# A change to a kernel

A Trainium2 kernel in raw Bass. Each change is traced through the code before it is run; then its result is given, and at the end why.

## The inputs

From the reference program:

~~~python
kernel_name = 'mk_flamingo_gated_d1_seqx_r8_f49a71'
~~~

The reference program's inputs, by name, type and shape:

~~~text
x: float32 [32, 64, 128]
ctx_1024: float32 [32, 64, 128]
g_xattn: float32 [1]
g_ffn: float32 [1]
L0_xattn_wq: float32 [128, 128]
L0_xattn_bq: float32 [128]
L0_xattn_wk: float32 [128, 128]
L0_xattn_bk: float32 [128]
L0_xattn_wv: float32 [128, 128]
L0_xattn_bv: float32 [128]
L0_xattn_wo: float32 [128, 128]
L0_xattn_bo: float32 [128]
L0_ffn_Wr: float32 [128, 8]
L0_ffn_br: float32 [8]
L0_ffn_Wg: float32 [8, 128, 512]
L0_ffn_Wu: float32 [8, 128, 512]
L0_ffn_Wd: float32 [8, 512, 128]
~~~

## The kernel

This version passes the check below. Parts that the changes do not touch are left out, as marked.

~~~python
from contextlib import ExitStack, contextmanager
import concourse.bass as bass
from concourse import mybir
ALU = mybir.AluOpType
ACT = mybir.ActivationFunctionType
AX = mybir.AxisListType
F32 = mybir.dt.float32
F16 = mybir.dt.float16
BF16 = mybir.dt.bfloat16
I32 = mybir.dt.int32
P = 128
NEG = -1.0e30
EPS = 1.0e-5
class LoopChain:
    def __init__(self, eng, chain, steps, turns):
        self.eng, self.chain, self.steps, self.turns = eng, chain, steps, turns
        self.snap = eng.snap
    @contextmanager
    def Fori(self, start, end):
        with self.eng.Fori(start, end) as i:
            self.chain.turn(i - start, self.steps)
            yield i
        self.chain.end(self.turns)
class Chain:
    def __init__(self, eng, sem):
        self.eng, self.sem, self.base, self.n, self.steps = eng, sem, 0, 0, 0
    def __call__(self, instruction):
        instruction.then_inc(self.sem, 1)
        self.n += 1
        self.eng.wait_ge(self.sem, self.base + self.n)
    def turn(self, i, steps):
        self.start, self.steps = self.n, steps
        self.base = self.eng.snap(i * steps)
    def end(self, turns):
        assert self.n - self.start == self.steps, (self.n - self.start, self.steps)
        self.base, self.n = 0, self.start + self.steps * turns
def flamingo_gated_block(nc, x, ctx_in, g_xattn, g_ffn, wq, bq, wk, bk, wv, bv, wo, bo, Wr, br, Wg, Wu, Wd, out):
    B, T, D = x.shape
    E, _, H = Wg.shape
    HEADS = 16
    HD = D // HEADS
    SCALE = HD ** -0.5
    N = B * T
    NT = N // P
    NQ = NT // 4
    RS4 = 4
    HC = H // P
    K = 2
    FT = (N * K) // P + E - 1
    TRASH = E * N
    XROWS = TRASH + (FT - N * K // P) * P
    R6 = 6
    XW = 2 * D + 2
# ... lines 54 to 57 left out
    with ExitStack() as ctx:
        def sb(name, shape, dt):
            return ctx.enter_context(nc.sbuf_tensor(name, shape, dt))
        def sem(name):
            return ctx.enter_context(nc.semaphore(name))
        def dram(name, shape, dt):
            return nc.dram_tensor(name, shape, dt, kind="Internal").ap()
        parts = dram("parts", [NT, 6, P, P], F16)
        routed = dram("routed", [XROWS, XW], F16)
        expert_out = dram("expert_out", [N * K, D], F32)
        X = sb("X", [P, NT, D], F32)
        C = sb("C", [P, NT, D], F32)
        XN = sb("XN", [P, 2, 4, D], F32)
        xT = sb("xT", [P, 2, 512], F32)
        cT = sb("cT", [P, 2, 512], F32)
        QKX = sb("QKX", [P, 2 * K * 4 * XW], F16)
        QK = QKX[:, 0:4096].rearrange("p (a n h t) -> p a n h t", a=2, n=2, h=2)
# ... lines 75 to 80 left out
        WO = sb("WO", [P, D], F32)
# ... lines 82 to 99 left out
        before = sb("before", [P, P], BF16)
        ones_b = sb("ones_b", [P, P], BF16)
        QE = sb("QE", [P, RS4, 8, 4, 64], F16)
        KS = sb("KS", [P, RS4, 4, P], F16)
        VB = sb("VB", [P, NT, HEADS, 36], F16)
        VR = sb("VR", [P, 2, HEADS * 36], F16)
        VRw = VR[:, :, :].rearrange("p a n -> p (a n)").bitcast(F32).rearrange("p (a n) -> p a n", a=2)
        VBw = VB[:, :, :, :].rearrange("p t h w -> p (t h w)").bitcast(F32)
        MX = sb("MX", [P, 2, 8, 2], F32)
        P32 = sb("P32", [P, 2, 512], F32)
        PH = sb("PH", [P, 2, 1024], F16)
        PL = sb("PL", [P, 2, 1024], F16)
        SM = sb("SM", [P, 8, 18], F32)
        RS = sb("RS", [P, 8, 2], F32)
        YA = sb("YA", [P, NT, D], F32)
        stats = sb("stats", [P, NT, 6], F32)
        mv = sb("mv", [P, NT, 2], F32)
        ve = sb("ve", [P, NT], F32)
# ... lines 118 to 120 left out
        X2 = C
        O = sb("O", [P, 2, D], F32)
        OT = xT[:, 0, 0:2 * P].rearrange("p (a n) -> p a n", a=2)
# ... lines 124 to 127 left out
        XHL = [XHLa[:, 0], XHLa[:, 1], XHLb[:, 0], XHLb[:, 1]]
# ... lines 129 to 141 left out
        runs = sb("runs", [P, E], F32)
        gw = sb("gw", [P, NT, K], F32)
# ... lines 144 to 151 left out
        jbk = sb("jbk", [1, FT], F32)
        tile_row = sb("tile_row", [1, FT + 1], I32)
        tile_base = sb("tile_base", [1, FT + 9], I32)
        fill = sb("fill", [P, 5, XW], F16)
        WS = sb("WS", [P, 2, 3, 512], F32)
        EW = 4 * H + 2 * D * HC
        WE = sb("WE", [P, E * EW], F16)
        XG = sb("XG", [P, R6, XW], F16)
        XGT = sb("XGT", [P, 2, 2, P], F16)
        QEf = QE[:, :, :, :, :].rearrange("p a r g t -> p (a r g t)").bitcast(F32)
        SG = QEf[:, 0:2 * H].rearrange("p (a n) -> p a n", a=2)
        HF = QEf[:, 2 * H:4 * H].rearrange("p (a n) -> p a n", a=2)
        HH = sb("HH", [P, 2, 2, H], F16)
        HT = sb("HT", [P, 2, 2, H], F16)
        YS = sb("YS", [P, R6, D], F32)
        bank = [ctx.enter_context(nc.psum_tensor(f"bank{i}", [P, 512], F32)) for i in range(8)]
        def down_half(e, k):
            w = WE[:, bass.ds(e * EW + 4 * H, 2 * D * HC)]
            return w.rearrange("p (h k n) -> p k h n", h=HC, k=2)[:, k]
# ... lines 171 to 175 left out
        s_pool = sem("s_pool")
# ... lines 177 to 180 left out
        s_fill = sem("s_fill")
# ... lines 182 to 195 left out
        s_lo = sem("s_lo")
# ... lines 197 to 201 left out
        s_shift = sem("s_shift")
        s_st = [sem("s_st0"), sem("s_st1")]
        s_exp = [sem("s_exp0"), sem("s_exp1")]
        s_vr = sem("s_vr")
        s_ph = [sem("s_ph0"), sem("s_ph1")]
        s_pl = [sem("s_pl0"), sem("s_pl1")]
        s_pv = sem("s_pv")
# ... lines 209 to 217 left out
        s_rv = sem("s_rv")
        s_rrs = sem("s_rrs")
# ... lines 220 to 240 left out
        s_ht = sem("s_ht")
        s_htev = sem("s_htev")
        s_y = sem("s_y")
        s_yev = sem("s_yev")
        s_ysent = [sem(f"s_ysent{i}") for i in range(R6)]
        s_ya = [sem(f"s_ya{i}") for i in range(4)]
        s_fin = sem("s_fin")
        s_out = sem("s_out")
        N_CONST = 14
        BATCHES = ((0, 1), (2, 3))
        N_W = 4 + 2 + 6
        block = ctx.enter_context(nc.Block())
        def experts(eng, ffn_step, bases=None):
            load = bases or (lambda first, n, turn: None)
            load(0, 2, 0)
            ffn_step(0, 0, 0, True, False, False)
            ffn_step(1, 1, 0, True, True, False)
            with eng.Fori(0, R6) as turn:
                i = eng.snap(turn * R6)
                load(i, R6 + 2, turn)
                for u in range(2, 2 + R6):
                    ffn_step(i + u, u, i, True, True, True)
            load(FT - 3, 3, R6)
            ffn_step(FT - 1, 2, R6 * R6, "last", True, True)
            ffn_step(FT, 3, R6 * R6, False, True, True)
            ffn_step(FT + 1, 4, R6 * R6, False, False, True)
        def attention(eng, lead, follow):
            def steps(t0, i):
                for u in range(4):
                    if not isinstance(t0, int) or t0 + u + 2 < NT:
                        lead(t0 + u + 2, (u + 2) % 4, i + (u + 2) // 4)
                    follow(t0 + u, u, i)
            lead(0, 0, 0)
            lead(1, 1, 0)
            steps(0, 0)
            with eng.Fori(1, NQ - 1) as i:
                steps(eng.snap(4 * i), i)
            steps(NT - 4, NQ - 1)
        def load_expert(eng, e, par):
            eng.dma_start(WS[:, par, 0, :], Wg[bass.ds(e, 1)].rearrange("o d h -> (o d) h")).then_inc(s_ws[par], 16)
            eng.dma_start(WS[:, par, 1, :], Wu[bass.ds(e, 1)].rearrange("o d h -> (o d) h")).then_inc(s_ws[par], 16)
            eng.dma_start(WS[:, par, 2, :].rearrange("p (c n) -> p c n", c=HC),
                          Wd[bass.ds(e, 1)].rearrange("o (c p) n -> p (o c) n", p=P)).then_inc(s_ws[par], 16)
        OCOL = 288
        xt_bank = [bank[7], bank[7], bank[0], bank[1]]
        lg_bank = [bank[7], bank[2]]
        rk_bank = [bank[7], bank[3]]
        RKC = [8 * E, 0]
        def tiles(quarters):
            return slice(4 * quarters[0], 4 * quarters[-1] + 4)
        YAf = [YA[:, 8 * i:8 * i + 8, :] for i in (0, 1)]
        YAq = [v.rearrange("p (t k) n -> p t (k n)", k=K) for v in YAf]
        YAk = [v.rearrange("p (t k) n -> p t k n", k=K) for v in YAf]
        @block.sync
        def _(sp):
            for n, w in enumerate((wq, wk, wv, wo)):
                sp.dma_start(w_nat[:, n, :], w).then_inc(s_weights, 16)
            for t in range(NQ):
                sp.dma_start(X[:, 4 * t:4 * t + 4, :], x_t[:, 4 * t:4 * t + 4, :]).then_inc(s_x[t], 16)
            for t in range(NQ):
                sp.dma_start(C[:, 4 * t:4 * t + 4, :], c_t[:, 4 * t:4 * t + 4, :]).then_inc(s_c[t], 16)
            def write_parts(t, par):
                sp.wait_ge(s_lo, 3 * t + 2)
                for c, (q_half, k_half) in enumerate(((0, 0), (0, 1), (1, 0))):
                    for n, half in enumerate((q_half, k_half)):
                        sp.dma_start(parts[4 * t:4 * t + 4, 3 * (1 - n) + c].rearrange("t p k -> p t k"),
                                     QK[:, par, n, half, :].rearrange("p (t k) -> p t k", t=4)).then_inc(s_parts[par], 16)
            def load_stack(t, u):
                for r in range(4):
                    rows = slice(32 * r, 32 * r + 24)
                    sp.dma_start(QE[rows, u, :, r, :],
                                 parts_q[bass.ds(t, 1), r].rearrange("t p (a q) -> (t p) a q", q=64)).then_inc(s_stack[u], 16)
                sp.dma_start(KS[:, u, :, :].rearrange("p g k -> p (g k)"),
                             parts_k[bass.ds(t, 1)].rearrange("t r p k -> (t r) p k")).then_inc(s_stack[u], 16)
            sp.wait_ge(s_dconsts, 3)
            write_parts(0, 0)
            sp.wait_ge(s_parts[0], 96)
            for u in range(RS4):
                load_stack(u, u)
                if u + 1 < NQ:
                    write_parts(u + 1, (u + 1) % 2)
            for p_ in (0, 1):
                sp.wait_ge(s_parts[p_], 2 * 96)
            sp.wait_ge(s_consts, N_CONST)
            r_fill = routed.rearrange("(n p m) w -> n p (m w)", p=P, m=5)
            def fill_rows(n):
                sp.dma_start(r_fill[bass.ds(n, 1)].rearrange("o p w -> (o p) w"),
                             fill[:, :, :].rearrange("p m w -> p (m w)")).then_inc(s_fill, 16)
            with sp.Fori(0, NQ - 1) as i:
                for u in range(RS4):
                    sp.wait_ge(s_st[1], 4 * i + u + 1)
                    load_stack(4 * i + u + 4, u)
                    for n in (0, 1):
                        fill_rows(8 * i + (2 * u + n))
            for n in range(8 * (NQ - 1), r_fill.shape[0]):
                fill_rows(n)
            sp.wait_ge(s_fill, 16 * r_fill.shape[0])
            sp.wait_ge(s_sent, 16 * K * NT)
            sp.wait_ge(s_table, 2)
            def load_rows(j, u):
                row = sp.value_load(tile_row[0:1, bass.ds(j, 1)], min_val=0, max_val=XROWS - P)
                sp.dma_start(XG[:, u, :], routed[bass.ds(row, P), :]).then_inc(s_xg[u], 16)
            for j in range(R6):
                load_rows(j, j)
            with sp.Fori(1, 6) as i:
                for u in range(R6):
                    sp.wait_ge(s_ysent[u], i * 16)
                    load_rows(R6 * i + u, u)
            for u in range(FT - 6 * R6):
                sp.wait_ge(s_ysent[u], 6 * 16)
                load_rows(6 * R6 + u, u)
            for u in range(R6):
                sp.wait_ge(s_ysent[u], 16 * (7 if u < FT - 6 * R6 else 6))
            r_out = expert_out[0:N * K, :].rearrange("(t p k) n -> p t (k n)", p=P, k=K)
            for q in range(NQ):
                if q >= 2:
                    sp.wait_ge(s_fin, q - 1)
                sp.dma_start(YAq[q % 2], r_out[:, 4 * q:4 * q + 4, :]).then_inc(s_ya[q], 16)
            for q in range(NQ):
                sp.wait_ge(s_fin, q + 1)
                sp.dma_start(out_t[:, 4 * q:4 * q + 4, :], X2[:, 4 * q:4 * q + 4, :]).then_inc(s_out, 16)
            sp.wait_ge(s_out, 16 * NQ)
        @block.gpsimd
        def _(pool):
            const = Chain(pool, s_consts)
            pool.memset(ident[:, :], 0.0).then_inc(s_pool, 1)
            pool.wait_ge(s_pool, 1)
            def diagonal(t):
                const(pool.affine_select(out=t[:, :], in_=t[:, :], compare_op=ALU.not_equal, fill=1.0,
                                         base=0, pattern=[[-1, P]], channel_multiplier=1))
# ... lines 371 to 376 left out
            pool.memset(shift_m[:, :, :], 0.0)
            pool.memset(before[:, :], 1.0)
            pool.memset(ones_b[:, :], 1.0)
            pool.memset(fill[:, :, :].rearrange("p m w -> p (m w)").bitcast(F32), 0.0).then_inc(s_pool, 1)
            pool.wait_ge(s_pool, 2)
            for t in (ident16, identb):
                diagonal(t)
# ... lines 384 to 399 left out
            const(pool.memset(VB[64:P, :, :, 17:18], 1.0))
            const(pool.iota(eint[:, :], pattern=[[1, E]], channel_multiplier=0))
            const(pool.iota(jint[:, :], pattern=[[1, FT]], channel_multiplier=0))
            const(pool.memset(fill[:, :, 2 * D:XW].bitcast(I32), N * K))
            def low_halves(i, par):
                e = 2 * i + par
                pool.wait_ge(s_wh[par], i + 1)
                g_hi, u_lo = WE[:, bass.ds(e * EW, 2 * H)], WE[:, bass.ds(e * EW + 2 * H, 2 * H)]
                pool.tensor_tensor(u_lo, WS[:, par, 0:2, :].rearrange("p k n -> p (k n)"), g_hi, ALU.subtract)
                pool.tensor_tensor(down_half(e, 1),
                                   WS[:, par, 2, :].rearrange("p (h n) -> p h n", h=HC),
                                   down_half(e, 0),
                                   ALU.subtract).then_inc(s_wl[par], 1)
            def lead(t, u, i):
                if not (isinstance(t, int) and t < 2):
                    pool.wait_ge(s_pv, t - 1)
                pool.tensor_copy(VRw[:, u % 2, :], VBw[:, bass.ds(t * 288, 288)]).then_inc(s_vr, 1)
            def follow(t, u, i):
                if u % 2 and not (isinstance(t, int) and t == NT - 1):
                    low_halves(i, u // 2)
                    if not (isinstance(i, int) and i == NQ - 1):
                        pool.wait_ge(s_wl[u // 2], i + 1)
                        load_expert(pool, 2 * i + u // 2 + 2, u // 2)
            load_expert(pool, 0, 0)
            load_expert(pool, 1, 1)
            pool.wait_ge(s_lo, 3 * NQ)
            for p_ in (0, 1):
                pool.wait_ge(s_parts[p_], 2 * 96)
            ids = Chain(pool, s_ids)
            for q in range(NQ):
                ids(pool.iota(XHL[q][:, :, :, 2 * D:XW].bitcast(I32).rearrange("p k t o -> p k (t o)"),
                              pattern=[[1, K], [K * P, 4]], base=4 * K * P * q, channel_multiplier=K))
            attention(pool, lead, follow)
            pool.wait_ge(s_fill, 16 * 27)
            for n, quarters in enumerate(BATCHES):
                pool.wait_ge(s_pos, n + 1)
                for q in quarters:
# ... lines 437 to 440 left out
                            pool.indirect_dma_start(
                                out=routed[:, :], out_offset=bass.IndirectOffsetOnAxis(ap=pos[:, k, t:t + 1], axis=0),
                                in_=XHL[q][:, k, j, :], in_offset=None).then_inc(s_sent, 16)
                if n == 0:
                    low_halves(NQ - 1, 1)
            last_row = pool.to_reg(N * K - 1)
            def scatter(j, u):
                pool.wait_ge(s_table, 2)
                pool.wait_ge(s_yev, j + 1)
                pool.sem_inc(s_turns, 1)
                pool.indirect_dma_start(
                    out=expert_out[:, :],
                    out_offset=bass.IndirectOffsetOnAxis(ap=XG[:, u, 2 * D:XW].bitcast(I32), axis=0),
                    in_=YS[:, u, :], in_offset=None,
                    bounds_check=last_row, oob_is_err=False).then_inc(s_ysent[u], 16)
            with pool.Fori(0, 6) as i:
                for u in range(R6):
                    scatter(R6 * i + u, u)
            for u in range(FT - 6 * R6):
                scatter(6 * R6 + u, u)
        @block.scalar
        def _(act):
            step = Chain(act, s_act)
            for n, b_dram in enumerate((bq, bk)):
# ... lines 465 to 472 left out
            for wT, b, scale in ((wqT, bank[0], SCALE), (wkT, bank[1], 1.0)):
                act.activation(wT[:, :].rearrange("c (d r g) -> c g r d", d=HD, r=4),
                               b[:, 0:P].rearrange("c (g r d) -> c g r d", d=HD, r=4), ACT.Copy, scale=scale)\
                   .then_inc(s_wev, 1)
            act.activation(wvT[:, :], bank[2][:, 0:P], ACT.Copy).then_inc(s_wev, 1)
            act.activation(woT[:, :], bank[3][:, 0:P], ACT.Copy).then_inc(s_wev, 1)
            act.wait_ge(s_wt, 2)
            act.activation(WO[:, :], bank[4][:, 0:P], ACT.Copy).then_inc(s_wev, 1)
            act.wait_ge(s_weights, 16 * N_W)
            act.activation(tg[:, :], gx[:, :], ACT.Tanh).then_inc(s_tanh, 1)
            def rsqrt(v_ready, n, done, ts):
                act.wait_ge(v_ready, n)
                step(act.activation(lnv[:, ts], ve[:, ts], ACT.Ln))
                act.activation(r0[:, ts], lnv[:, ts], ACT.Exp, scale=-0.5).then_inc(done, 1)
            rsqrt(s_var, 1, s_rs, slice(0, NT))
            act.wait_ge(s_bias, 1)
            for t in range(NQ):
                par = t % 2
                act.wait_ge(s_tr, 2 * t + 1)
                act.activation(cT[:, par, :], bank[1][:, :], ACT.Copy).then_inc(s_trev, 1)
                act.wait_ge(s_tr, 2 * t + 2)
                act.activation(xT[:, par, :], bank[0][:, :], ACT.Copy).then_inc(s_trev, 1)
                if t >= 2:
                    act.wait_ge(s_parts[par], 96)
# ... lines 497 to 507 left out
                v.then_inc(s_hi, 1)
            def output_out(t, u):
                act.wait_ge(s_ot, t + 1)
                turned = bank[6][0:64, P:3 * P].rearrange("p (b r q) -> p r b q", b=2, r=2)
                for r in (0, 1):
                    last = act.activation(OT[64 * r:64 * r + 64, u % 2, :].rearrange("p (b q) -> p b q", b=2),
                                          turned[:, r], ACT.Copy)
                last.then_inc(s_otev, 1)
            def normed_out(q):
                act.wait_ge(s_x2t, q + 1)
                act.activation(XN2T[:, q % 2, :], xt_bank[q][:, :], ACT.Copy).then_inc(s_x2ev, 1)
            def weights_high(i, par):
                act.wait_ge(s_ws[par], 48 * (i + 1))
                act.activation(WE[:, bass.ds((2 * i + par) * EW, 2 * H)],
                               WS[:, par, 0:2, :].rearrange("p k n -> p (k n)"), ACT.Copy)
                act.activation(down_half(2 * i + par, 0),
                               WS[:, par, 2, :].rearrange("p (h n) -> p h n", h=HC), ACT.Copy).then_inc(s_wh[par], 1)
            def shift(u):
                act.activation(shift_m[64:80, u % 2, :], bank[6][0:16, 0:P], ACT.Copy, scale=-1.0).then_inc(s_shift, 1)
            def lead(t, u, i):
                if isinstance(t, int) and t == 1:
                    act.wait_ge(s_mt, 1)
                    shift(0)
            def follow(t, u, i):
                end = t if isinstance(t, int) else 2
                later = end > 0
                if end == NT - 2:
                    normed_out(1)
                for gp in (0, 1):
                    act.wait_ge(s_st[gp], t + 1)
                    if later:
                        act.wait_ge(s_pl[gp], t)
                    act.activation(P32[:, gp, :], bank[2 + gp][:, :], ACT.Exp).then_inc(s_exp[gp], 1)
                    act.wait_ge(s_exp[gp], t + 1)
                    act.activation(PH[:, u % 2, 512 * gp:512 * gp + 512], P32[:, gp, :], ACT.Copy).then_inc(s_ph[gp], 1)
                    if gp == 0 and end >= 2:
                        output_out(t - 2, u)
                if not (isinstance(t, int) and t == NT - 1):
                    shift(u + 1)
                if u % 2 and end != NT - 1:
                    weights_high(i, u // 2)
                if end == NT - 4:
                    rsqrt(s_rv, 1, s_rrs, tiles(BATCHES[0]))
                if end == NT - 3:
                    normed_out(0)
            attention(act, lead, follow)
            output_out(NT - 2, 0)
            output_out(NT - 1, 1)
            weights_high(NQ - 1, 1)
            rsqrt(s_rv, 2, s_rrs, tiles(BATCHES[1]))
            act.wait_ge(s_gin, 1)
            act.activation(m2[:, tiles(BATCHES[0])], m2[:, tiles(BATCHES[0])], ACT.Exp).then_inc(s_gexp, 1)
            for q in BATCHES[1]:
                normed_out(q)
            act.wait_ge(s_gin, 2)
            act.activation(m2[:, tiles(BATCHES[1])], m2[:, tiles(BATCHES[1])], ACT.Exp).then_inc(s_gexp, 1)
            def silu(s, p):
                act.wait_ge(s_gu, s + 1)
                act.activation(SG[:, p, :], bank[p][:, :], ACT.Silu).then_inc(s_silu, 1)
            def high(s, p):
                act.wait_ge(s_h, s + 1)
                act.activation(HH[:, p, 0, :], HF[:, p, :], ACT.Copy).then_inc(s_hh, 1)
            def hidden_out(s, p):
                act.wait_ge(s_ht, s + 2)
                act.activation(HT[:, p, :, :].rearrange("p k n -> p (k n)"), bank[4 + p][:, :].bitcast(F16), ACT.Copy)\
                   .then_inc(s_htev, 1)
            def ffn_step(s, u, i, gu, th, dn):
                if gu:
                    silu(s, u % 2)
                    high(s, u % 2)
                if th:
                    hidden_out(s - 1, (u + 1) % 2)
            experts(act, ffn_step)
        @block.tensor
        def _(pe):
            def mm(o, a, b, start, stop=False):
                return pe.matmul(o, a, b, start=start, stop=stop, skip_group_check=True)
            pe.wait_ge(s_consts, 1)
# ... lines 586 to 594 left out
            pe.wait_ge(s_wev, 4)
            mm(bank[5][:, 0:P], bvb[:, :], woT[:, :], True, True).then_inc(s_wt, 1)
            pe.wait_ge(s_wev, 5)
            pe.wait_ge(s_bias, 1)
            for t in range(NQ):
# ... lines 600 to 609 left out
                if t >= 2:
                    pe.wait_ge(s_lo, 3 * (t - 1))
                pe.wait_ge(s_trev, 2 * t + 1)
                mm(bank[4 + par][:, :], wkT[:, :], cT[:, par, :], True, True).then_inc(s_qkv, 1)
                pe.wait_ge(s_trev, 2 * t + 2)
                mm(bank[2 + par][:, :], wqT[:, :], xT[:, par, :], True, True).then_inc(s_qkv, 1)
                for j in range(4):
                    v = mm(bank[6 + par][:, P * j:P * j + P], cT[:, par, P * j:P * j + P], wvT[:, :], j == 0, True)
                v.then_inc(s_qkv, 1)
            pe.wait_ge(s_consts, N_CONST)
            def turn_output(t, u):
                for b in (0, 1):
                    at = P + P * b
                    tr = pe.transpose(bank[6][0:64, at:at + P], O[:, u % 2, 64 * b:64 * b + 64], ident[:, :])
                tr.then_inc(s_ot, 1)
            def project(t, u):
                pe.wait_ge(s_otev, t + 1)
                mm(bank[4 + u % 2][:, OCOL:OCOL + P], OT[:, u % 2, :], WO[:, :], True, True).then_inc(s_op, 1)
            def turn_normed(q):
                pe.wait_ge(s_xn2, q + 1)
                if q == 1:
                    pe.wait_ge(s_x2ev, q)
                for j in range(4):
                    tr = pe.transpose(xt_bank[q][:, P * j:P * j + P], XN2[:, 4 * q + j, :], ident[:, :])
                tr.then_inc(s_x2t, 1)
            def route(n, q):
                pe.wait_ge(s_x2ev, BATCHES[n][-1] + 1)
                for j in range(4):
                    at = E * (4 * (q % 2) + j)
                    lgm = mm(lg_bank[n][:, at:at + E], XN2T[:, q % 2, P * j:P * j + P], wr_sb[:, :], at == 0, True)
                lgm.then_inc(s_lg, 1)
            def count(n):
                pe.wait_ge(s_oh, n + 1)
                ts = tiles(BATCHES[n])
                end = ts.stop + (ts.stop == NT)
                at = lambda t: RKC[n] + E * (t - ts.start)
                mm(rk_bank[n][:, at(ts.start):at(ts.stop)], before[:, :], ohb[:, ts, :].rearrange("p t e -> p (t e)"), n == 1)
                for i in range(end - 1):
                    first = max(i + 1, ts.start)
                    rk = mm(rk_bank[n][:, at(first):at(end)], ones_b[:, :],
                            ohb[:, i, :].unsqueeze(1).to_broadcast([P, end - first, E]), False, True)
                rk.then_inc(s_rk, 1)
            def max_rows(u):
                pe.transpose(bank[6][0:16, 0:P], MX[:, u % 2, :, :].rearrange("p v b -> p (v b)"), ident[:, :])\
                  .then_inc(s_mt, 1)
            def lead(t, u, i):
                first = isinstance(t, int) and t == 0
                pe.wait_ge(s_stack[u], 80 * (i + 1))
                if not first:
                    pe.wait_ge(s_max, t)
                for b in (0, 1):
                    toks = slice(64 * b, 64 * b + 64)
                    mm(bank[b][:, :], identb[:, :], mask_q[:, :].unsqueeze(1).to_broadcast([P, 8, 64]), True)
                    for rp in (0, 1):
                        for g in range(4):
                            at = 64 * (4 * rp + g)
                            sc = mm(bank[b][:, at:at + 64],
                                    QE[:, u, 2 * g + b, 2 * rp:2 * rp + 2, :].rearrange("p r q -> p (r q)"),
                                    KS[:, u, g, toks], False, True)
                    sc.then_inc(s_sc[b], 1)
                if isinstance(t, int) and t == 1:
                    pe.wait_ge(s_lo, 3 * (NQ - 1))
                    max_rows(0)
            def products(t, u):
                tpar = u % 2
                pe.wait_ge(s_vr, t + 1)
                pe.wait_ge(s_pl[1], t + 1)
                if not (isinstance(t, int) and t < 2):
                    pe.wait_ge(s_x2, t - 1)
                for g in range(4):
                    for r in range(4):
                        r1, at = 64 * (r % 2), 36 * (2 * g + r // 2)
                        col, at_v = 256 * g + 64 * r, 36 * (4 * g + r)
                        mm(bank[4 + tpar][r1:r1 + 64, at:at + 36], PH[:, tpar, col:col + 64], VR[:, tpar, at_v:at_v + 36],
                           g == 0 and r < 2)
                        pv = mm(bank[4 + tpar][r1:r1 + 64, at:at + 18], PL[:, tpar, col:col + 64], VR[:, tpar, at_v:at_v + 18], False, True)
                pv.then_inc(s_pv, 1)
            def follow(t, u, i):
                pe.wait_ge(s_shift, t + 1)
                end = t if isinstance(t, int) else 2
                if end == NT - 2:
                    pe.wait_ge(s_max, NT)
                if end < NT - 1:
                    max_rows(u + 1)
                if end == NT - 2:
                    turn_normed(1)
                if end == 0:
                    pe.wait_ge(s_lo, 3 * NQ)
                for gp in (0, 1):
                    if gp == 1 and end >= 2:
                        pe.wait_ge(s_o, t - 1)
                    for g2 in (0, 1):
                        for rp in (0, 1):
                            at = 256 * g2 + 128 * rp
                            mm(bank[2 + gp][:, at:at + P], shift_w[:, 4 * rp + 2 * gp + g2, :],
                               shift_m[:, u % 2, :], g2 == 0 and rp == 0)
                    if gp == 1 and end >= 2:
                        turn_output(t - 2, u)
                    for g2 in (0, 1):
                        for b in (0, 1):
                            toks = slice(64 * b, 64 * b + 64)
                            st = mm(bank[2 + gp][64 * b:64 * b + 64, 256 * g2:256 * g2 + 256],
                                    KS[:, u, 2 * gp + g2, toks],
                                    QE[:, u, 2 * (2 * gp + g2) + b, :, :].rearrange("p r q -> p (r q)"), False, True)
                    st.then_inc(s_st[gp], 1)
                if end == NT - 1:
                    count(0)
                if end > 0:
                    products(t - 1, u + 3)
                if end >= 2:
                    project(t - 2, u)
                if end == NT - 3:
                    turn_normed(0)
                if end == NT - 2:
                    route(0, 0)
                    route(0, 1)
            attention(pe, lead, follow)
            pe.wait_ge(s_o, NT - 1)
            turn_output(NT - 2, 0)
            products(NT - 1, 1)
            project(NT - 2, 0)
            pe.wait_ge(s_o, NT)
            turn_output(NT - 1, 1)
# ... lines 733 to 738 left out
            def rows_in(u, i, done):
                pe.wait_ge(s_xg[u % R6], arrived[u // R6])
                for k in (0, 1):
                    tr = pe.transpose(bank[6][:, :].bitcast(F16)[:, P * k:P * k + P], XG[:, u % R6, P * k:P * k + P],
                                      ident16[:, :])
                tr.then_inc(done, 1)
            arrived = {}
            base = {}
            def load_bases(first, n, turn):
                for ahead in (0, 1):
                    count = 16 * (turn + 1 + ahead)
                    arrived[ahead] = count if isinstance(turn, int) else pe.snap(count)
                _, values = nc.values_load_multi_w_load_instructions(
                    tile_base[0:1, bass.ds(first, n)], engines=(mybir.EngineType.PE,), min_val=0, max_val=(E - 1) * EW,
                    skip_runtime_bounds_check_because="the table holds min(expert, E - 1) * EW")
                base.update(enumerate(values))
            def gate_up(s, u):
                p = u % 2
                pe.wait_ge(s_xtev, s + 1)
                for n, (half, w) in enumerate(((0, 0), (0, 1), (1, 0))):
                    for gu in (0, 1):
                        g = mm(bank[2 * gu + p][:, :], XGT[:, p, half, :],
                               WE[:, bass.ds(base[u] + (2 * H * w + H * gu), H)], n == 0, n == 2)
                g.then_inc(s_gu, 1)
            def hidden_rows(s, u):
                p = u % 2
                pe.wait_ge(s_hl, s + 2)
                for k in (0, 1):
                    for hc in range(HC):
                        at = H * k + P * hc
                        tr = pe.transpose(bank[4 + p][:, :].bitcast(F16)[:, at:at + P], HH[:, p, k, P * hc:P * hc + P],
                                          ident16[:, :])
                tr.then_inc(s_ht, 1)
            def down(s, u):
                p = u % 2
                pe.wait_ge(s_htev, s + 3)
                for hc in range(HC):
                    at = base[u] + (4 * H + 2 * D * hc)
                    mm(bank[7][:, 0:256], HT[:, p, 0, P * hc:P * hc + P], WE[:, bass.ds(at, 2 * D)], hc == 0)
                    y = mm(bank[7][:, 0:P], HT[:, p, 1, P * hc:P * hc + P], WE[:, bass.ds(at, D)], False, hc == HC - 1)
                y.then_inc(s_y, 1)
            def ffn_step(s, u, i, gu, th, dn):
                if gu:
                    gate_up(s, u)
                if gu and gu != "last":
                    rows_in(u + 1, i, s_xt)
                if th:
                    hidden_rows(s - 1, u - 1)
                if dn and not th:
                    pe.wait_ge(s_yev, FT - 1)
                if dn:
                    down(s - 2, u - 2)
# ... lines 791 to 797 left out
        def _(dve):
# ... lines 799 to 803 left out
            def norm_stats(src, q):
                for t in range(4 * q, 4 * q + 4):
                    last = dve.bn_stats(stats[:, t, :], src[:, t, :])
                step(last)
            def norm_var(ts, ready):
                for t in range(ts.start, ts.stop):
                    last = dve.bn_aggr(mv[:, t, :], stats[:, t, :])
                step(last)
                dve.tensor_scalar(ve[:, ts], mv[:, ts, 1], EPS, None, ALU.add).then_inc(ready, 1)
            def norm_scale(ts, estimate, n):
                dve.wait_ge(estimate, n)
                step(dve.tensor_tensor(nt[:, ts], r0[:, ts], r0[:, ts], ALU.mult))
                step(dve.tensor_tensor(nt[:, ts], nt[:, ts], ve[:, ts], ALU.mult))
                step(dve.tensor_scalar(nt[:, ts], nt[:, ts], -0.5, 1.5, ALU.mult, ALU.add))
                step(dve.tensor_tensor(nt[:, ts], nt[:, ts], r0[:, ts], ALU.mult))
            def norm_apply(dst, src, q, done):
                for j in range(4):
                    t = 4 * q + j
                    last = dve.tensor_scalar(dst[:, j, :], src[:, t, :], mv[:, t, 0:1], nt[:, t:t + 1],
                                             ALU.subtract, ALU.mult)
                last.then_inc(done, 1)
# ... lines 825 to 874 left out
            def after_attention(t, u):
                dve.wait_ge(s_op, t + 1)
                at = bass.ds(t * P, P)
                dve.scalar_tensor_tensor(out=X2f[:, at], in0=bank[4 + u % 2][:, OCOL:OCOL + P],
                                         scalar=tg[:, 0:1], in1=Xf[:, at], op0=ALU.mult, op1=ALU.add).then_inc(s_x2, 1)
                dve.wait_ge(s_x2, t + 1)
                dve.bn_stats(statsf[:, bass.ds(t * 6, 6)], X2f[:, at]).then_inc(s_stats, 1)
            def first_of(oh, vals, top, ts):
                n = ts.stop - ts.start
                b = lambda v: v[:, ts].unsqueeze(2).to_broadcast([P, n, E])
                step(dve.tensor_reduce(top[:, ts], vals[:, ts, :], AX.X, ALU.max))
                step(dve.tensor_tensor(oh[:, ts, :], vals[:, ts, :], b(top), ALU.is_equal))
                step(dve.tensor_tensor(oh[:, ts, :], oh[:, ts, :], tie[:, :].unsqueeze(1).to_broadcast([P, n, E]), ALU.mult))
                step(dve.tensor_reduce(tm[:, ts], oh[:, ts, :], AX.X, ALU.max))
                step(dve.tensor_tensor(oh[:, ts, :], oh[:, ts, :], b(tm), ALU.is_equal))
            def expert_rows(q):
                t4 = tiles((q,))
                step(dve.tensor_copy(XHL[q][:, 0, :, 0:D], XN2[:, t4, :]))
                step(dve.tensor_tensor(XHL[q][:, 0, :, D:2 * D], XN2[:, t4, :], XHL[q][:, 0, :, 0:D], ALU.subtract))
                dve.tensor_copy(XHL[q][:, 1, :, 0:2 * D], XHL[q][:, 0, :, 0:2 * D]).then_inc(s_xhl, 1)
# ... lines 895 to 918 left out
            def gate_weights(n):
                ts = tiles(BATCHES[n])
                dve.wait_ge(s_gexp, n + 1)
                step(dve.tensor_scalar(m1[:, ts], m2[:, ts], 1.0, None, ALU.add))
                step(dve.reciprocal(m1[:, ts], m1[:, ts]))
                step(dve.tensor_scalar(gw[:, ts, 0], m1[:, ts], tg[:, 1:2], None, ALU.mult))
                step(dve.tensor_tensor(gw[:, ts, 1], m2[:, ts], gw[:, ts, 0], ALU.mult))
            def lead(t, u, i):
                for b in (0, 1):
                    dve.wait_ge(s_sc[b], t + 1)
                    last = dve.tensor_reduce(MX[:, u % 2, :, b], bank[b][:, :].rearrange("p (v k) -> p v k", k=64),
                                             AX.X, ALU.max)
                last.then_inc(s_max, 1)
            def normalise(t, u):
                dve.wait_ge(s_pv, t + 1)
                pv = bank[4 + u % 2][:, 0:288].rearrange("p (v w) -> p v w", w=36)
                step(dve.tensor_reduce(SM[:, :, :], pv.rearrange("p v (k w) -> p v w k", k=2), AX.X, ALU.add))
                sm = SM[:, :, :].rearrange("p v (b w) -> p v b w", b=2)
                step(dve.reciprocal(RS[:, :, :], sm[:, :, :, 8]))
                dve.tensor_tensor(O[:, u % 2, :].rearrange("p (b v d) -> p v b d", b=2, d=HD),
                                  sm[:, :, :, 0:8], RS[:, :, :].unsqueeze(3).to_broadcast([P, 8, 2, HD]),
                                  ALU.mult).then_inc(s_o, 1)
            def follow(t, u, i):
                end = t if isinstance(t, int) else 2
                if end == NT - 4:
                    dve.wait_ge(s_stats, tiles(BATCHES[0]).stop)
                    norm_var(tiles(BATCHES[0]), s_rv)
                if end == NT - 3:
                    norm_scale(tiles(BATCHES[0]), s_rrs, 1)
                    norm_apply(XN2[:, 0:4, :], X2, 0, s_xn2)
                if end == NT - 1:
                    dve.wait_ge(s_xn2, 2)
                    expert_rows(0)
                for gp in (0, 1):
                    half = slice(512 * gp, 512 * gp + 512)
                    dve.wait_ge(s_ph[gp], t + 1)
                    dve.tensor_tensor(PL[:, u % 2, half], P32[:, gp, :], PH[:, u % 2, half], ALU.subtract).then_inc(s_pl[gp], 1)
                if end > 0:
                    if end > 1:
                        dve.wait_ge(s_o, t - 1)
                    normalise(t - 1, u + 3)
                if end > 1:
                    after_attention(t - 2, u)
                if end == NT - 3:
                    norm_apply(XN2[:, 4:8, :], X2, 1, s_xn2)
                if end == NT - 2:
                    choose(0)
                if end == NT - 1:
                    places(0)
# ... lines 968 to 999 left out
            dve.scalar_tensor_tensor(out=tile_row[:, 0:FT], in0=jex[:, :], scalar=float(N), in1=jbk[:, :],
                                     op0=ALU.mult, op1=ALU.add).then_inc(s_table, 1)
            dve.tensor_scalar(tile_base[:, 0:FT], jex[:, :], float(E - 1), float(EW), ALU.min, ALU.mult).then_inc(s_table, 1)
            def rows_out(u):
                dve.tensor_copy(XGT[:, u % 2, :, :].rearrange("p k n -> p (k n)"), bank[6][:, :].bitcast(F16)[:, 0:256])\
                   .then_inc(s_xtev, 1)
            def ffn_step(s, u, i, gu, th, dn):
                p = u % 2
                if gu and gu != "last":
                    dve.wait_ge(s_xt, s + 1)
                    rows_out(u + 1)
                if gu:
                    dve.wait_ge(s_silu, s + 1)
                    dve.tensor_tensor(HF[:, p, :], SG[:, p, :], bank[2 + p][:, :], ALU.mult).then_inc(s_h, 1)
                if dn:
                    dve.wait_ge(s_y, s + 1)
                    dve.tensor_reduce(YS[:, (u - 2) % R6, :], bank[7][:, 0:2 * P].rearrange("p (k n) -> p n k", k=2),
                                      AX.X, ALU.add).then_inc(s_yev, 1)
                if gu:
                    dve.wait_ge(s_hh, s + 1)
                    dve.tensor_tensor(HH[:, p, 1, :], HF[:, p, :], HH[:, p, 0, :], ALU.subtract).then_inc(s_hl, 1)
            dve.wait_ge(s_xt0, 1)
            rows_out(0)
            experts(dve, ffn_step)
            for q in range(NQ):
                dve.wait_ge(s_ya[q], 16)
                for k in range(K):
                    for j in range(4):
                        t = 4 * q + j
                        last = dve.scalar_tensor_tensor(out=X2[:, t, :], in0=YAk[q % 2][:, j, k, :],
                                                        scalar=gw[:, t, k:k + 1], in1=X2[:, t, :],
                                                        op0=ALU.mult, op1=ALU.add)
                    if k == 0:
                        step(last)
                last.then_inc(s_fin, 1)
_INS = ['x', 'ctx_1024', 'g_xattn', 'g_ffn', 'L0_xattn_wq', 'L0_xattn_bq', 'L0_xattn_wk', 'L0_xattn_bk', 'L0_xattn_wv',
        'L0_xattn_bv', 'L0_xattn_wo', 'L0_xattn_bo', 'L0_ffn_Wr', 'L0_ffn_br', 'L0_ffn_Wg', 'L0_ffn_Wu', 'L0_ffn_Wd']
def kernel(**inputs):
    import numpy as _np
    import concourse.bacc as _bacc
    from concourse import mybir as _mybir
    from concourse.bass_utils import run_bass_kernel_spmd as _run
    nc = _bacc.Bacc("TRN2", target_bir_lowering=False, num_devices=1)
    arrays, args = {}, []
    for name in _INS:
        a = _np.ascontiguousarray(inputs[name])
        arrays[f"in_{name}_dram"] = a
        args.append(nc.dram_tensor(f"in_{name}_dram", a.shape, _mybir.dt.from_np(a.dtype), kind="ExternalInput").ap())
    shape = inputs["x"].shape
    out = nc.dram_tensor("out_0_dram", shape, _mybir.dt.float32, kind="ExternalOutput").ap()
    flamingo_gated_block(nc, *args, out)
    r = _run(nc, [arrays], core_ids=[0])
    return r.results[0]["out_0_dram"]
~~~

## The check

Each version is built for the chip and then run in the instruction-level simulator with its race detector on. The run must end, and the outputs must be finite and agree with the reference within bounds. A version can fail by a data race, a semaphore race, a deadlock, NaN or inf, wrong values, a read of memory that it has not written, or a refusal by the build. The simulator fills memory that was never written with NaN and refuses most reads of bytes that still belong to an earlier tile.

## Change 1, to the kernel above

~~~diff
--- before.py
+++ after.py
@@ -102,16 +102,17 @@
         QE = sb("QE", [P, RS4, 8, 4, 64], F16)
         KS = sb("KS", [P, RS4, 4, P], F16)
         VB = sb("VB", [P, NT, HEADS, 36], F16)
-        VR = sb("VR", [P, 2, HEADS * 36], F16)
-        VRw = VR[:, :, :].rearrange("p a n -> p (a n)").bitcast(F32).rearrange("p (a n) -> p a n", a=2)
-        VBw = VB[:, :, :, :].rearrange("p t h w -> p (t h w)").bitcast(F32)
+        VW = HEADS * 36
+        VR = sb("VR", [P, 2, VW], F16)
+        VBf = VB[:, :, :, :].rearrange("p t h w -> p (t h w)")
         MX = sb("MX", [P, 2, 8, 2], F32)
         P32 = sb("P32", [P, 2, 512], F32)
         PH = sb("PH", [P, 2, 1024], F16)
         PL = sb("PL", [P, 2, 1024], F16)
         SM = sb("SM", [P, 8, 18], F32)
         RS = sb("RS", [P, 8, 2], F32)
-        YA = sb("YA", [P, NT, D], F32)
+        YA = VB[:, :, :, :].rearrange("p t h w -> p (t h w)")[:, 0:NT * K * D * 2].bitcast(F32)\
+            .rearrange("p (t n) -> p t n", t=NT)
         stats = sb("stats", [P, NT, 6], F32)
         mv = sb("mv", [P, NT, 2], F32)
         ve = sb("ve", [P, NT], F32)
@@ -152,7 +153,7 @@
         jbk = sb("jbk", [1, FT], F32)
         tile_row = sb("tile_row", [1, FT + 1], I32)
         tile_base = sb("tile_base", [1, FT + 9], I32)
-        fill = sb("fill", [P, 5, XW], F16)
+        fill = sb("fill", [P, XW], F16)
         WS = sb("WS", [P, 2, 3, 512], F32)
         EW = 4 * H + 2 * D * HC
         WE = sb("WE", [P, E * EW], F16)
@@ -202,7 +203,6 @@
         s_shift = sem("s_shift")
         s_st = [sem("s_st0"), sem("s_st1")]
         s_exp = [sem("s_exp0"), sem("s_exp1")]
-        s_vr = sem("s_vr")
         s_ph = [sem("s_ph0"), sem("s_ph1")]
         s_pl = [sem("s_pl0"), sem("s_pl1")]
         s_pv = sem("s_pv")
@@ -245,6 +245,8 @@
         s_ysent = [sem(f"s_ysent{i}") for i in range(R6)]
         s_ya = [sem(f"s_ya{i}") for i in range(4)]
         s_fin = sem("s_fin")
+        s_mix = [sem("s_mix0"), sem("s_mix1")]
+        s_finp = sem("s_finp")
         s_out = sem("s_out")
         N_CONST = 14
         BATCHES = ((0, 1), (2, 3))
@@ -288,9 +290,17 @@
         RKC = [8 * E, 0]
         def tiles(quarters):
             return slice(4 * quarters[0], 4 * quarters[-1] + 4)
-        YAf = [YA[:, 8 * i:8 * i + 8, :] for i in (0, 1)]
-        YAq = [v.rearrange("p (t k) n -> p t (k n)", k=K) for v in YAf]
-        YAk = [v.rearrange("p (t k) n -> p t k n", k=K) for v in YAf]
+        def combine(eng, q, half_done, n):
+            eng.wait_ge(s_ya[q], 16)
+            for k in range(K):
+                for t in range(4 * q, 4 * q + 4):
+                    last = eng.scalar_tensor_tensor(out=X2[:, t, :], in0=YA[:, t, D * k:D * k + D],
+                                                    scalar=gw[:, t, k:k + 1], in1=X2[:, t, :],
+                                                    op0=ALU.mult, op1=ALU.add)
+                if k == 0:
+                    last.then_inc(half_done, 1)
+                    eng.wait_ge(half_done, n)
+            return last
         @block.sync
         def _(sp):
             for n, w in enumerate((wq, wk, wv, wo)):
@@ -322,18 +332,16 @@
             for p_ in (0, 1):
                 sp.wait_ge(s_parts[p_], 2 * 96)
             sp.wait_ge(s_consts, N_CONST)
-            r_fill = routed.rearrange("(n p m) w -> n p (m w)", p=P, m=5)
+            r_fill = routed.rearrange("(n p m) w -> n p m w", p=P, m=15)
             def fill_rows(n):
-                sp.dma_start(r_fill[bass.ds(n, 1)].rearrange("o p w -> (o p) w"),
-                             fill[:, :, :].rearrange("p m w -> p (m w)")).then_inc(s_fill, 16)
+                sp.dma_start(r_fill[bass.ds(n, 1)].rearrange("o p m w -> (o p) m w"),
+                             fill[:, :].unsqueeze(1).to_broadcast([P, 15, XW])).then_inc(s_fill, 16)
             with sp.Fori(0, NQ - 1) as i:
                 for u in range(RS4):
                     sp.wait_ge(s_st[1], 4 * i + u + 1)
                     load_stack(4 * i + u + 4, u)
-                    for n in (0, 1):
-                        fill_rows(8 * i + (2 * u + n))
-            for n in range(8 * (NQ - 1), r_fill.shape[0]):
-                fill_rows(n)
+                    if u < 3:
+                        fill_rows(3 * i + u)
             sp.wait_ge(s_fill, 16 * r_fill.shape[0])
             sp.wait_ge(s_sent, 16 * K * NT)
             sp.wait_ge(s_table, 2)
@@ -353,11 +361,12 @@
                 sp.wait_ge(s_ysent[u], 16 * (7 if u < FT - 6 * R6 else 6))
             r_out = expert_out[0:N * K, :].rearrange("(t p k) n -> p t (k n)", p=P, k=K)
             for q in range(NQ):
-                if q >= 2:
-                    sp.wait_ge(s_fin, q - 1)
-                sp.dma_start(YAq[q % 2], r_out[:, 4 * q:4 * q + 4, :]).then_inc(s_ya[q], 16)
-            for q in range(NQ):
-                sp.wait_ge(s_fin, q + 1)
+                sp.dma_start(YA[:, 4 * q:4 * q + 4, :], r_out[:, 4 * q:4 * q + 4, :]).then_inc(s_ya[q], 16)
+            for q in (0, 3, 1, 2):
+                if q == 3:
+                    sp.wait_ge(s_finp, 1)
+                else:
+                    sp.wait_ge(s_fin, q + 1)
                 sp.dma_start(out_t[:, 4 * q:4 * q + 4, :], X2[:, 4 * q:4 * q + 4, :]).then_inc(s_out, 16)
             sp.wait_ge(s_out, 16 * NQ)
         @block.gpsimd
@@ -377,7 +386,7 @@
             pool.memset(shift_m[:, :, :], 0.0)
             pool.memset(before[:, :], 1.0)
             pool.memset(ones_b[:, :], 1.0)
-            pool.memset(fill[:, :, :].rearrange("p m w -> p (m w)").bitcast(F32), 0.0).then_inc(s_pool, 1)
+            pool.memset(fill[:, :].bitcast(F32), 0.0).then_inc(s_pool, 1)
             pool.wait_ge(s_pool, 2)
             for t in (ident16, identb):
                 diagonal(t)
@@ -400,7 +409,7 @@
             const(pool.memset(VB[64:P, :, :, 17:18], 1.0))
             const(pool.iota(eint[:, :], pattern=[[1, E]], channel_multiplier=0))
             const(pool.iota(jint[:, :], pattern=[[1, FT]], channel_multiplier=0))
-            const(pool.memset(fill[:, :, 2 * D:XW].bitcast(I32), N * K))
+            const(pool.memset(fill[:, 2 * D:XW].bitcast(I32), N * K))
             def low_halves(i, par):
                 e = 2 * i + par
                 pool.wait_ge(s_wh[par], i + 1)
@@ -411,9 +420,7 @@
                                    down_half(e, 0),
                                    ALU.subtract).then_inc(s_wl[par], 1)
             def lead(t, u, i):
-                if not (isinstance(t, int) and t < 2):
-                    pool.wait_ge(s_pv, t - 1)
-                pool.tensor_copy(VRw[:, u % 2, :], VBw[:, bass.ds(t * 288, 288)]).then_inc(s_vr, 1)
+                pass
             def follow(t, u, i):
                 if u % 2 and not (isinstance(t, int) and t == NT - 1):
                     low_halves(i, u // 2)
@@ -422,7 +429,6 @@
                         load_expert(pool, 2 * i + u // 2 + 2, u // 2)
             load_expert(pool, 0, 0)
             load_expert(pool, 1, 1)
-            pool.wait_ge(s_lo, 3 * NQ)
             for p_ in (0, 1):
                 pool.wait_ge(s_parts[p_], 2 * 96)
             ids = Chain(pool, s_ids)
@@ -430,7 +436,7 @@
                 ids(pool.iota(XHL[q][:, :, :, 2 * D:XW].bitcast(I32).rearrange("p k t o -> p k (t o)"),
                               pattern=[[1, K], [K * P, 4]], base=4 * K * P * q, channel_multiplier=K))
             attention(pool, lead, follow)
-            pool.wait_ge(s_fill, 16 * 27)
+            pool.wait_ge(s_fill, 16 * 9)
             for n, quarters in enumerate(BATCHES):
                 pool.wait_ge(s_pos, n + 1)
                 for q in quarters:
@@ -441,8 +447,7 @@
                             pool.indirect_dma_start(
                                 out=routed[:, :], out_offset=bass.IndirectOffsetOnAxis(ap=pos[:, k, t:t + 1], axis=0),
                                 in_=XHL[q][:, k, j, :], in_offset=None).then_inc(s_sent, 16)
-                if n == 0:
-                    low_halves(NQ - 1, 1)
+            low_halves(NQ - 1, 1)
             last_row = pool.to_reg(N * K - 1)
             def scatter(j, u):
                 pool.wait_ge(s_table, 2)
@@ -458,6 +463,7 @@
                     scatter(R6 * i + u, u)
             for u in range(FT - 6 * R6):
                 scatter(6 * R6 + u, u)
+            combine(pool, NQ - 1, s_mix[1], 1).then_inc(s_finp, 1)
         @block.scalar
         def _(act):
             step = Chain(act, s_act)
@@ -540,8 +546,12 @@
                     act.activation(P32[:, gp, :], bank[2 + gp][:, :], ACT.Exp).then_inc(s_exp[gp], 1)
                     act.wait_ge(s_exp[gp], t + 1)
                     act.activation(PH[:, u % 2, 512 * gp:512 * gp + 512], P32[:, gp, :], ACT.Copy).then_inc(s_ph[gp], 1)
-                    if gp == 0 and end >= 2:
-                        output_out(t - 2, u)
+                    if gp == 0:
+                        if end >= 2:
+                            output_out(t - 2, u)
+                        if end == 0:
+                            act.wait_ge(s_lo, 3 * NQ)
+                        act.activation(VR[:, u % 2, :], VBf[:, bass.ds(t * VW, VW)], ACT.Copy)
                 if not (isinstance(t, int) and t == NT - 1):
                     shift(u + 1)
                 if u % 2 and end != NT - 1:
@@ -672,7 +682,6 @@
                     max_rows(0)
             def products(t, u):
                 tpar = u % 2
-                pe.wait_ge(s_vr, t + 1)
                 pe.wait_ge(s_pl[1], t + 1)
                 if not (isinstance(t, int) and t < 2):
                     pe.wait_ge(s_x2, t - 1)
@@ -1021,17 +1030,8 @@
             dve.wait_ge(s_xt0, 1)
             rows_out(0)
             experts(dve, ffn_step)
-            for q in range(NQ):
-                dve.wait_ge(s_ya[q], 16)
-                for k in range(K):
-                    for j in range(4):
-                        t = 4 * q + j
-                        last = dve.scalar_tensor_tensor(out=X2[:, t, :], in0=YAk[q % 2][:, j, k, :],
-                                                        scalar=gw[:, t, k:k + 1], in1=X2[:, t, :],
-                                                        op0=ALU.mult, op1=ALU.add)
-                    if k == 0:
-                        step(last)
-                last.then_inc(s_fin, 1)
+            for q in range(NQ - 1):
+                combine(dve, q, s_mix[0], q + 1).then_inc(s_fin, 1)
 _INS = ['x', 'ctx_1024', 'g_xattn', 'g_ffn', 'L0_xattn_wq', 'L0_xattn_bq', 'L0_xattn_wk', 'L0_xattn_bk', 'L0_xattn_wv',
         'L0_xattn_bv', 'L0_xattn_wo', 'L0_xattn_bo', 'L0_ffn_Wr', 'L0_ffn_br', 'L0_ffn_Wg', 'L0_ffn_Wu', 'L0_ffn_Wd']
 def kernel(**inputs):
~~~

### Trace

1. The diff, in order.
 - `VR` keeps its size. `VRw` and `VBw` go, `VBf` is new, and `YA` becomes an F32 view of `VB`'s bytes.
 - `fill` shrinks to [P, XW].
 - `s_vr` goes; `s_mix[0..1]` and `s_finp` come.
 - `combine` replaces `YAq`/`YAk` and DVE's last loop.
 - sp: `r_fill` uses m=15 with a broadcast source, the fill schedule is new, `YA` loads go unrecycled, and output order is 0, 3, 1, 2.
 - pool: memsets take the new `fill` shape. `lead` is empty, the `s_lo` wait goes, the fill wait is 16 * 9, `low_halves(NQ - 1, 1)` moves after both batches, and `combine` runs for q=3.
 - act: copies `VB` to `VR` in `follow`, with a wait on `s_lo` at t=0.
 - PE: `products` loses its `s_vr` wait.
 - DVE: `combine` for q=0..2.

2. Sizes. The loops fit NT=16, NQ=4, D=P=128, E=8, FT=39, XW=258. `VB` holds 16*576 = 9216 F16 per partition. `YA` takes 16*2*128*2 = 8192 of them, so 4096 F32, viewed [P,16,256]. `r_out[:, 4q:4q+4, :]` is [P,4,256], which matches. The column slice D*k:D*k+D gives slot k. SBUF use falls, because the old `YA` and four fifths of `fill` are gone. Shapes hold.

3. Fill. XROWS = 16384 + 7*128 = 17280, and 17280/(128*15) = 9 blocks. The loop runs i=0..2 with u=0..2, so 3i+u covers 0..8 once each. The total is 144, matching both `16 * r_fill.shape[0]` and `16 * 9`. The source repeats with step 0 and each destination element is named once; the Trainium skill's DMA page allows a repeating source. The memset of [P,258] F16 as F32 is 129 words, and the id column 256:258 is one I32. Both precede sp's `wait_ge(s_consts, N_CONST)`, and the number of `const` calls is unchanged.

4. Is `VR[t]` written before PE reads it, now that `s_vr` is gone? Act's order in `follow(t)` is: PH copy for gp 0, `output_out`, VR copy, then the gp 1 Exp and the PH copy that increments `s_ph[1]`. DVE waits `s_ph[1] >= t+1`, subtracts, and increments `s_pl[1]`. `products(t)` waits `s_pl[1] >= t+1`. ScalarE is a strict FIFO, as the Trainium skill's PSUM page states, and the act also waits on the gp 1 Exp after the VR copy. `weights_high` uses the same shape: two activations, with the increment on the second only. At t=0, `s_pl[1] >= 1` follows the copy into slot 0; at t=15 PE waits for 16.

5. Can act overwrite `VR[u % 2]` while `products(t-2)` still reads it? The pool's `s_pv` wait is gone. For t >= 2 act first runs `output_out(t - 2, u)`, which waits `s_ot >= t-1`. That increment comes from `turn_output(t-2)` in PE's `follow(t)`, after `wait_ge(s_o, t - 1)`. `s_o` reaches t-1 only when `normalise(t-2)` has waited `s_pv >= t-1`, the end of `products(t-2)`. For t=2: `s_ot >= 1` needs `s_o >= 1` and so `s_pv >= 1`. For t=7 inside the loop `end` is 2, so the branch is emitted and the values are 6. For t=15: `s_ot >= 14`, after `s_pv >= 14`. Tiles 0 and 1 use fresh slots. The hazard is closed by the `output_out` wait, which sits just ahead of the copy.

6. Who wrote `VB` before act's copy? Low halves are covered by `act.wait_ge(s_lo, 3 * NQ)` at t=0. The pool's ones columns are `const` memsets. PE waits `s_consts` at N_CONST before attention, and act's `s_st[0] >= 1` comes from a later PE matmul. Can the new wait hang? PE already waits `s_lo` 12 in its `follow(0)` before `s_st[0]`, so act waits on nothing new. The copy is F16 to F16 with FP32 inside, which keeps the values. No fault here.

7. Pool's removed `s_lo` wait also stood before the `ids` iotas, which write into `XHL`. `XHLb` probably shares `QKX` with `QK`. Remaining waits are `s_parts[0]` and `s_parts[1]` >= 192. There are four `write_parts` calls, two per parity, with six DMAs each, so 192 is the full count and every parts DMA has finished reading `QK`. Each waited `s_lo >= 3t+2`, so the q and k halves were done; the third increment of a quarter appears to belong to V. Where `XHLb` lives and how the omitted low-half code orders its three increments is not printed, and the printed lines show no conflict.

8. Pool without `s_pv` waits may run ahead. `low_halves` waits `s_wh`, and `load_expert` waits `s_wl` before refilling `WS`, so neither relied on `s_pv`. The moved `low_halves(3, 1)` now follows `s_pos >= 2`. A cycle would need PE or DVE to want `s_wl[1] = 4` before `places(1)`; the PE lines 733 to 738 are left out. The low weights are first read in `gate_up`, after routing, so nothing printed makes a cycle.

9. `YA` over `VB`: can sp's load land before act's last VB read? sp first waits all `s_ysent`, which follow `s_yev`, which follow `s_y`, and PE's `down` follows act's `s_htev`. Those activations come after attention on act. All 16 reads of `VB` are therefore over. Each quarter has its own `YA` rows and its own `s_ya[q]`, so dropping the `s_fin` throttle leaves no reuse.

10. `combine`. DVE q=0,1,2 increments `s_mix[0]` to 1, 2, 3 and waits the same. Pool uses `s_mix[1]` at 1 and increments `s_finp` once. The returned instruction is the k=1 one, carrying a single increment. Quarters of `X2` are disjoint between the engines. `gw` and `X2` were finished by DVE before `experts`, and pool reaches them through `s_yev`, `s_ysent` and `s_ya[3]`. The GPSIMD page warns that Pool instructions are no barrier between cores; here each core stays in its own partitions and the k=0 to k=1 step is waited. sp's output waits 1, `s_finp` 1, 2, 3 are all reachable.

11. Legality of `scalar_tensor_tensor` on pool: operands are all SBUF F32 with a [P,1] scalar, no PSUM. The Trainium skill does not say whether this engine takes that operation, so a build refusal remains a residual risk. `activation` with a register offset in SBUF is already used by `weights_high`.

12. Weighing. No step leads to a failure. The riskiest new access is act's rewrite of `VR`, closed by `act.wait_ge(s_ot, t + 1)` inside `output_out(t - 2, u)`. Residual doubt sits with the omitted placement of `XHLb` and of the `s_wl` wait, and with the pool operation. The forecast is a pass.

Verdict before the run: it passes the check (chance of passing: 80 in 100).

### Result

The version was refused by the build.

~~~text
ValueError: I-895: Engine Pool is invalid for TensorScalarPtr instruction. Must be DVE. A scalar_tensor_tensor runs only on the Vector engine (DVE), and the compiler refuses the program. Use nc.vector.scalar_tensor_tensor
  line 1050, in kernel: flamingo_gated_block(nc, *args, out)
  line 372, in flamingo_gated_block: @block.gpsimd
  line 466, in _: combine(pool, NQ - 1, s_mix[1], 1).then_inc(s_finp, 1)
  line 297, in combine: last = eng.scalar_tensor_tensor(out=X2[:, t, :], in0=YA[:, t, D * k:D * k + D],
~~~

## Trying a fix

The message refuses `scalar_tensor_tensor` on Pool: the instruction, TensorScalarPtr, must run on DVE. Step 11 left that question open. The old closing loop ran all four quarters on DVE; the change's `combine(pool, NQ - 1, s_mix[1], 1)` passes Pool as `eng`, so the build stops at the first call, for k=0. `combine(dve, ...)` is legal, and no other printed Pool line has the slip. A repair must give Pool operations that it takes while leaving it quarter 3. `low_halves` already runs `tensor_tensor` on Pool, so each slot can be multiplied in place by a broadcast of `gw` and then added to `X2`, with a completion wait between dependent steps. Moving the quarter to DVE would undo the split.

~~~diff
--- before.py
+++ after.py
@@ -464,5 +464,12 @@
             for u in range(FT - 6 * R6):
                 scatter(6 * R6 + u, u)
-            combine(pool, NQ - 1, s_mix[1], 1).then_inc(s_finp, 1)
+            mix = Chain(pool, s_mix[1])
+            t4 = tiles((NQ - 1,))
+            pool.wait_ge(s_ya[NQ - 1], 16)
+            for k in range(K):
+                slot = YA[:, t4, D * k:D * k + D]
+                mix(pool.tensor_tensor(slot, slot, gw[:, t4, k].unsqueeze(2).to_broadcast([P, 4, D]), ALU.mult))
+            mix(pool.tensor_tensor(X2[:, t4, :], X2[:, t4, :], YA[:, t4, 0:D], ALU.add))
+            pool.tensor_tensor(X2[:, t4, :], X2[:, t4, :], YA[:, t4, D:2 * D], ALU.add).then_inc(s_finp, 1)
         @block.scalar
         def _(act):
~~~

Pool now issues only `tensor_tensor`, on F32 operands in SBUF. `s_mix[1]` counts 1, 2, 3, each waited, and the last add raises `s_finp` to the 1 that sp waits for. The products overwrite only quarter 3 of `YA`, which nothing else reads, and no tensor is added. The act, PE and DVE blocks were not built yet, and the removed `s_lo` wait before the `ids` iotas rests on left-out lines, so a second fault may show. Chance of passing: 77 in 100.

The patched version passed the check.

The run confirms that Pool takes the two multiplies and two adds, and that the doubt about the removed `s_lo` wait, which rests on left-out lines, brought no failure; nothing was run on a chip. The patch cures the fault for the check and keeps quarter 3 on Pool. It gives up the fused operation and the raw `YA` values of that quarter. Another place to mend is `combine` itself, with a `tensor_tensor` body for Pool.

## Why change 1 failed

The deciding rule comes from the build's own message: a `scalar_tensor_tensor` is an instruction for the Vector engine alone, wherever its operands lie. Before the change that held because the closing loop stood in DVE's block and named `dve` outright. Operands, semaphores and ordering play no part in the refusal.

On a chip. The build refuses this version, so no program exists and nothing reaches a chip.

The trace in hindsight. Step 11 is where the forecast failed. It reached the right place, "Legality of `scalar_tensor_tensor` on pool", but checked only the memories, dtype and the [P,1] scalar, and carried on with "a residual risk". Step 12 then ranked the `VR` rewrite as the riskiest new access, and its "No step leads to a failure" is false, because the call that step 11 looked at stops the build.

The printed code gave a warning, though not the rule. Every printed `scalar_tensor_tensor` of the passing kernel is issued by `dve`. Its printed pool compute consists of `memset`, `affine_select`, `iota`, `tensor_copy` and `tensor_tensor`. The pool call was thus the first printed use of this instruction on that engine.

The counts recheck: 17280 rows in 9 fill blocks, 8192 F16 for `YA` within 9216, and `s_ot >= 1` before act's copy at t = 2. The patched version keeps the `VB` alias, the 9-block fill, act's `VR` copy and the unthrottled loads into `YA`, and it passed with them.

To carry over. When a change moves an instruction to another engine, or into a helper that takes the engine as an argument, check for each engine passed that it accepts that instruction.
